# A change to a kernel

A Trainium2 kernel in raw Bass. Each change is traced through the code before it is run; then its result is given, and at the end why.

## The inputs

From the reference program:

~~~python
kernel_name = 'mk_early_fusion_d1_tok_img768_r4_2cabc1'
~~~

The reference program's inputs, by name, type and shape:

~~~text
x: float32 [8, 3, 96, 96]
txt: float32 [8, 512, 192]
L0_tok_W: float32 [192, 768]
L0_tok_b: float32 [192]
L0_attn_Wq: float32 [192, 192]
L0_attn_Wk: float32 [192, 192]
L0_attn_Wv: float32 [192, 192]
L0_attn_Wo: float32 [192, 192]
L0_attn_gammas: float32 [3]
L0_attn_gn_weight: float32 [192]
L0_attn_gn_bias: float32 [192]
L0_ffn_router_w: float32 [16, 192]
L0_ffn_w1: float32 [192, 3072]
L0_ffn_w2: float32 [3072, 192]
~~~

## The kernel

This version passes the check below. Parts that the changes do not touch are left out, as marked.

~~~python
import math
from contextlib import ExitStack
import concourse.bass as bass
from concourse import mybir
F32 = mybir.dt.float32
F32R = mybir.dt.float32r
ALU = mybir.AluOpType
ACT = mybir.ActivationFunctionType
AX = mybir.AxisListType
P = 128
B = 8
D = 192
IMG = 36
TXT = 512
L = IMG + TXT
NT = -(-L // P)
LAST = L - (NT - 1) * P
HALF = L // 2
H = 3
HD = D // H
# ... lines 21 to 38 left out
TOKENS = B * L
# ... lines 40 to 49 left out
DECAY_L = 127 + L + 1
# ... lines 51 to 72 left out
GN_BANK = 3
# ... lines 74 to 78 left out
LAST_WO = (4, 5, 2)
LAST_GN = {6: 4, 7: 3}
# ... lines 81 to 85 left out
PT_AT = {4: 0, 2: L, 3: L + 3 * P, 1: L + 7 * P, 0: L + 9 * P}
def score_at(hh, I):
    two_banks, third = SCORE_BANKS[hh]
    if I in (2, 3):
        return 512 * third + (I - 2) * (L - 2 * P)
    return 512 * two_banks + {0: 0, 1: L, 4: L + L - P}[I]
def nth(b, per, k):
    return b * per + k
def early_fusion(nc, first_patches, patches, txt, tok_w, tok_b, tok_b_row, gammas, gn_w, gn_b, attn_w, w1, w2, out):
# ... lines 95 to 100 left out
    with ctx:
# ... lines 102 to 130 left out
        gam = sg("gam", [P, H])
        drow = sg("drow", [P, H, DECAY_L])
# ... lines 133 to 137 left out
        both = overlay(
            [("decay", [P, H, L], F32), ("xn", [P, NT, 256], F32),
             ("xa_hi", [P, LX], F32R), ("xa_lo", [P, LX], F32R), ("xb", [P, LX], F32R),
             ("q01_hi", [P, L], F32R), ("q01_lo", [P, L], F32R), ("k01_hi", [P, L], F32R), ("k01_lo", [P, L], F32R),
             ("q2", [P, L], F32R), ("k2_hi", [P, L], F32R), ("k2_lo", [P, L], F32R),
# ... lines 143 to 152 left out
        pt = sb("pt", [P, L + 10 * P])
# ... lines 154 to 156 left out
        (ot0, ot1), (out_a, out_r, x2_raw) = overlay(
            [("ot0", [P, 2, L], F32), ("ot1", [P, 2, L], F32)],
# ... lines 159 to 169 left out
        y = sb("y", [P, 3, L], F32R)
# ... lines 171 to 175 left out
        neg_half, zeros = sb("neg_half", [P, NT]), sb("zeros", [P, NT])
# ... lines 177 to 183 left out
        squares, gmean = sb("squares", [P, L]), sb("gmean", [P, 2])
# ... lines 185 to 191 left out
        decay_rows = nc.dram_tensor("decay_rows", [H, P * DECAY_L], F32).ap()
# ... lines 193 to 196 left out
        ld_aw, ld_pat, ld_gam, ld_gn = [sem("ld_aw0"), sem("ld_aw1")], [sem("ld_pat0"), sem("ld_pat1"), sem("ld_pat2")], sem("ld_gam"), sem("ld_gn")
# ... lines 198 to 200 left out
        decay_built, decay_stored, ld_decay = sem("decay_built"), sem("decay_stored"), sem("ld_decay")
# ... lines 202 to 215 left out
        first_normed = sem("first_normed")
        x2t_done, x2_hi, x2_lo = sem("x2t_done"), sem("x2_hi"), sem("x2_lo")
        lg_done, l_sub, l_exp = sem("lg_done"), sem("l_sub"), sem("l_exp")
        comb_ready, ct_done, ct_copied, ct_stored = sem("comb_ready"), sem("ct_done"), sem("ct_copied"), sem("ct_stored")
        tick = {n: sem(f"tick_{n}") for n in ("dve", "pool", "pe")}
        ld_w1, ld_w2, w1_split = sem("ld_w1"), [sem("ld_w2_0"), sem("ld_w2_1")], sem("w1_split")
        rw_ready, w2_split = sem("rw_ready"), sem("w2_split")
        ld_gate = [sem(f"ld_gate{i}") for i in range(4)]
        up_done, gelu_done, gated, act_hi_ready, act_lo_ready = sem("up_done"), sem("gelu_done"), sem("gated"), sem("act_hi_ready"), sem("act_lo_ready")
        down_done, sums_read, out_ready = sem("down_done"), sem("sums_read"), sem("out_ready")
        main_done, main_ready = sem("main_done"), sem("main_ready")
        out_stored, ld_rb = [sem(f"out_stored{i}") for i in range(2)], [sem(f"ld_rb{i}") for i in range(2)]
        xn2_turned, x2_stored, ld_x2, ct_turned = sem("xn2_turned"), sem("x2_stored"), [sem("ld_x2_0"), sem("ld_x2_1")], sem("ct_turned")
        lg_turned, lg_placed = sem("lg_turned"), sem("lg_placed")
        h_stored, ld_res = sem("h_stored"), [sem(f"ld_res{i}") for i in range(3)]
        block = ctx.enter_context(nc.Block())
        def apart(eng, name):
            eng.sem_inc(tick[name], 1)
        def iterations(body):
            for b in range(B):
                body(b, tail=b > 0, later=b > 1, more=b < B - 1, ahead=b < B - 2)
        LB = B - 1
        STEPS = NTT * NW
        def tokens(ap, b, I):
            return ap[:rows(I), bass.ds(b, 1), I, :].rearrange("p a d -> p (a d)")
        @block.sync
        def _(sp):
            def load_h(b0, b1, s):
                src = txt[b0:b1]
                sp.dma_start(h[IMG:P, b0:b1, 0, :], src[:, 0:P - IMG, :].rearrange("b p d -> p b d")).then_inc(s, 16)
                for I in range(1, NT - 1):
                    lo = I * P - IMG
                    sp.dma_start(h[:, b0:b1, I, :], src[:, lo:lo + P, :].rearrange("b p d -> p b d")).then_inc(s, 16)
                sp.dma_start(h[0:LAST, b0:b1, NT - 1, :], src[:, TXT - LAST:TXT, :].rearrange("b p d -> p b d")).then_inc(s, 16)
            sp.dma_start(pat[:, :, 0:IMG], first_patches).then_inc(ld_pat[0], 16)
            for i in range(2):
                part = slice(i * KT // 2, (i + 1) * KT // 2)
                sp.dma_start(tokw[:, part, :], tok_w[:, part, :]).then_inc(ld_pat[i], 16)
            sp.dma_start(tokb_row[:, :], tok_b_row.partition_broadcast(IMG)).then_inc(ld_bias, 16)
            load_h(0, 1, ld_h0)
            sp.dma_start(pat[:, :, IMG:B * IMG], patches).then_inc(ld_pat[2], 16)
            sp.dma_start(tokb[:, :], tok_b).then_inc(ld_pat[2], 16)
            sp.dma_start(aw_raw[:, :, 0:QK_W], attn_w[:, :, 0:QK_W]).then_inc(ld_aw[0], 16)
# ... lines 259 to 265 stand in the diff
            sp.dma_start(decay[:, :, :], shifted[:, :, 0:L]).then_inc(ld_decay, 16)
            load_h(1, 2, ld_h1)
            sp.dma_start(w1_raw, w1[:, :, 0:W1_SHARE]).then_inc(ld_w1, 16)
            load_h(2, B, ld_h)
            def store_ct(t):
                n = width(t)
                cols = comb_dram[:, FROM[t]:FROM[t] + n]
                if t < BY_BLOCKS:
                    sp.wait_ge(ct_copied, t + 1)
                    sp.dma_start(cols, ct[:, 0:n]).then_inc(ct_stored, 16)
                    return
                sp.wait_ge(ct_turned, t - BY_BLOCKS + 1)
                dst = cols.rearrange("e (g i c) -> i e g c", g=segs(t), c=BLOCK)
                for i in range(ct_dmas(t)):
                    src = ct_t[i * BLOCK:i * BLOCK + E, 0:segs(t) * BLOCK].rearrange("e (g c) -> e g c", c=BLOCK)
                    sp.dma_start(dst[i], src).then_inc(ct_stored, 16)
            def x2_rows(t):
                return x2_dram[0:D * width(t)].rearrange("(d n) -> d n", d=D)
            def store_x2(t):
                g = segs(t)
                sp.wait_ge(xn2_turned, t - BY_BLOCKS + 1)
                dst = x2_rows(t).rearrange("(j f) (g i c) -> i f g j c", f=BLOCK, g=g, c=BLOCK)
                for i in range(width(t) // g // BLOCK):
                    src = xn2_t[i * BLOCK:(i + 1) * BLOCK, 0:g, :].rearrange("f g (j c) -> f g j c", c=BLOCK)
                    sp.dma_start(dst[i], src).then_inc(x2_stored, 16)
            def load_x2(t):
                n = width(t)
                sp.wait_ge(x2_stored, 16 * sum(width(u) // segs(u) // BLOCK for u in range(BY_BLOCKS, t + 1)))
                sp.dma_start(x2_raw[:, 0, 0:n], x2_rows(t)[0:P, :]).then_inc(ld_x2[0], 16)
                for p0 in (0, HD):
                    sp.dma_start(x2_raw[p0:p0 + HD, 1, 0:n], x2_rows(t)[P:D, :]).then_inc(ld_x2[1], 16)
            def place_logits(t):
                sp.wait_ge(lg_turned, t - BY_BLOCKS + 1)
                n = width(t) // segs(t) // BLOCK
                for i in range(n):
                    src = lg_t[:, 0:width(t)].rearrange("c (g i e) -> c i g e", g=segs(t), e=BLOCK)[:, i, :, :]
                    sp.dma_start(lg[i * BLOCK:(i + 1) * BLOCK, 0:segs(t), :], src).then_inc(lg_placed, 16)
            def block_views(rows_, t):
                by_block = rows_[FROM[t]:FROM[t] + width(t), :].rearrange("(m c) (j f) -> j c m f", c=BLOCK, f=BLOCK)
                for j in range(OUT_DMAS):
                    part, q = divmod(j, P // BLOCK)
                    mine = rb[t % 2][q * BLOCK:(q + 1) * BLOCK, part, 0:width(t)]
                    yield by_block[j], mine.rearrange("c (m f) -> c m f", f=BLOCK)
# ... lines 309 to 313 left out
            def store_h(u):
                sp.wait_ge(wo_added, nth(u, 3, 3))
                dst = h_dram[bass.ds(u * L, L), :]
                src = h[:, bass.ds(u, 1), :, :].rearrange("p a t d -> p (a t) d")
                sp.dma_start(dst[0:(NT - 1) * P, :].rearrange("(t p) d -> p t d", p=P), src[:, 0:NT - 1, :]).then_inc(h_stored, 16)
                sp.dma_start(dst[(NT - 1) * P:L, :], src[0:LAST, NT - 1, :]).then_inc(h_stored, 16)
# ... lines 320 to 383 left out
            sp.wait_ge(h_stored, 32 * B)
            load_rb(0)
            for t in range(1, NTT):
                nxt = t + 1 < NTT
                sp.wait_ge(ct_stored, ct_after(t))
                gates(t, 0, 8)
                if nxt:
                    store_x2(t + 1)
                gates(t, 8, 10)
                if nxt:
                    load_x2(t + 1)
                gates(t, 10, 14)
                if nxt:
                    place_logits(t + 1)
                store_out(t - 1)
                if t + 2 < NTT:
                    load_res(t + 2)
                load_rb(t)
                gates(t, 14, 16)
                if nxt:
                    store_ct(t + 1)
            store_last()
            for i in range(2):
                sp.wait_ge(out_stored[i], 16 * OUT_DMAS * len(range(i, NTT, 2)))
        @block.gpsimd
        def _(pool):
            pool.memset(ident[:, :], 0.0)
            pool.drain()
            pool.affine_select(out=ident[:, :], in_=ident[:, :], compare_op=ALU.not_equal, fill=1.0,
                               base=0, pattern=[[-1, P]], channel_multiplier=1).then_inc(consts, 1)
            pool.memset(zeros[:, :], 0.0)
            pool.memset(neg_half[:, :], -0.5).then_inc(consts, 1)
            for t in (0, 1):
                pool.memset(sc[t][:, :], NEG)
                pool.memset(pr[t][:, OFF[NT - 1]:], 0.0)
            pool.drain()
            for t in (0, 1):
                for I in range(1, NT):
                    at = OFF[I] + WIDTH[I] - (NT - 1)
                    last = pool.memset(sc[t][:, at:at + I], 0.0)
            last.then_inc(consts, 1)
            pool.memset(head_mean[:, :], 0.0)
# ... lines 426 to 431 stand in the diff
                pool.tensor_tensor(rs[:, :], ve[:, :], neg_half[:, 0:n], ALU.pow)
                pool.tensor_tensor(nmean[:, :], zeros[:, 0:n], m2[:, :, 0], ALU.subtract)
                pool.drain()
                pool.tensor_tensor(nmean[:, :], nmean[:, :], rs[:, :], ALU.mult).then_inc(ready, 1)
            def twice(normed, n, dst, ready):
                pool.wait_ge(normed, n)
                apart(pool, "pool")
                pool.tensor_copy(dst[:, :, D:256], dst[:, :, P:D]).then_inc(ready, 1)
            def norm_next(b):
                pool.drain()
                pool.wait_ge(xt_done, nth(b - 1, 2, 2))
                apart(pool, "pool")
                for I in range(NT):
                    r = rows(I)
                    pool.tensor_scalar(xn[:r, I, 0:D], tokens(h, b, I), rstd[:r, I:I + 1], nmr[:r, I:I + 1], ALU.mult, ALU.add)
                pool.drain()
                pool.tensor_copy(xn[:, :, D:256], xn[:, :, P:D]).then_inc(xn_ready, 1)
            def halve_w1(b):
                pool.wait_ge(ld_w1, nth(b, 16, 16))
                pool.wait_ge(probs_ready, nth(b, H, 2))
                apart(pool, "pool")
                if isinstance(b, int) and b == 0:
                    pool.wait_ge(aw_lo_ready, 2)
                    pool.wait_ge(embt_copied, 5)
                    pool.wait_ge(ld_decay, 16)
                cols = bass.ds(b * W1_SHARE, W1_SHARE)
                for c in range(2):
                    pool.tensor_copy(w1_hi[:, c, cols], w1_raw[:, c, :])
                pool.drain()
                for c in range(2):
                    last = pool.tensor_tensor(w1_lo[:, c, cols], w1_raw[:, c, :], w1_hi[:, c, cols], ALU.subtract)
                last.then_inc(w1_split, 1)
            rstd_of(0, ln1_var, rstd, mv, veps, nmr, ln1_rstd)
            pool.wait_ge(ld_gn, 32)
            def gn_coefficients(t):
                pool.wait_ge(gn_read, nth(t, 1, 1))
                if t == LB:
                    pool.wait_ge(y_hi, nth(LB - 1, 2, 2))
                apart(pool, "pool")
                pool.tensor_tensor(gmean[:, :], gtot[:, :, 0], gtot[:, :, 1], ALU.add)
                pool.drain()
                pool.tensor_tensor(gsquare[:, :], gmean[:, :], gmean[:, :], ALU.mult)
                pool.drain()
# ... lines 475 to 478 left out
                pool.tensor_tensor(grstd[:, :], gvar[:, :], neg_half[:, 0:2], ALU.pow)
                pool.drain()
                pool.tensor_tensor(gscale[:, :], grstd[:, :], gnw[:, :], ALU.mult)
                pool.drain()
                pool.tensor_tensor(gsub[:, :], gmean[:, :], gscale[:, :], ALU.mult)
                pool.drain()
                pool.tensor_tensor(gshift[:, :], gnb[:, :], gsub[:, :], ALU.subtract).then_inc(y_coeff, 1)
            def y_values(t):
# ... lines 487 to 490 left out
                for i, r in enumerate(Y_ROWS):
                    pool.drain()
                    pool.tensor_scalar(o[:r, i, :], o[:r, i, :], gscale[:r, i:i + 1], gshift[:r, i:i + 1], ALU.mult, ALU.add)
# ... lines 494 to 504 left out
            def split_w2(p):
                part, raw = slice(p * W2_PART, (p + 1) * W2_PART), w2_raw[p % 2]
                pool.wait_ge(ld_w2[p % 2], 16 * (p // 2 + 1))
                if p == 0:
                    pool.wait_ge(probs_ready, nth(LB, H, H))
# ... lines 510 to 546 left out
        def _(sc_eng):
# ... lines 548 to 550 left out
            a.dma_start(gam[:, :], gammas.partition_broadcast(P)).then_inc(ld_gam, 16)
# ... lines 552 to 563 left out
            def second_norm(t, half=None):
                n = segs(t)
                r = width(t) // n
                which = range(n) if half is None else (range(2), range(2, n))[half]
                if 0 in which:
                    a.wait_ge(ln2_rstd, t + 1)
                for g in which:
                    last = a.activation(xn2[:r, g, 0:D], res[t % 3][:r, g, :], ACT.Identity, bias=nmrb[:r, g:g + 1],
                                        scale=rstdb[:r, g:g + 1])
                if n - 1 in which:
                    last.then_inc(ln2_normed, 1)
# ... lines 575 to 600 left out
            def exps(b, hh, tiles=range(NT)):
                s = hh % 2
                if hh == 0 and not (isinstance(b, int) and b == 0):
                    a.wait_ge(pt_done, nth(b - 1, 4 * H, 4 * H))
                for I in tiles:
                    if I == 0:
                        a.wait_ge(nm_ready, nth(b, 2 * H, 2 * hh + 1))
                    elif I == 1:
                        a.wait_ge(nm_ready, nth(b, 2 * H, 2 * hh + 2))
# ... lines 610 to 616 left out
            def pt_copy(b, hh, groups=(0, 1, 2, 3), banks=None):
                for g in groups:
                    bank = (banks or PT_BANKS[hh])[g]
                    a.wait_ge(pt_done, nth(b, 4 * H, 4 * hh + g + 1))
# ... lines 621 to 642 left out
            def square(t, i):
                r = Y_ROWS[i]
                a.wait_ge(o_copied, nth(t, 3, i + 2))
                last = a.activation(squares[:r, :], ot[t % 2][:r, i, :], ACT.Square, accum_out=gsums[t % 2][:r, i, 2:3])
                if i:
                    last.then_inc(gn_part, 1)
            def gn_totals(t, bank=GN_BANK):
                a.wait_ge(gn_sum, nth(t, 1, 1))
                if t:
                    a.wait_ge(y_coeff, nth(t - 1, 1, 1))
                copy(gtot[:, :, :], ps[:, bank, GN_AT:GN_AT + 6].rearrange("p (i k) -> p i k", i=2)).then_inc(gn_read, 1)
# ... lines 654 to 656 left out
            def y_round(t, i):
                if i == 0:
                    a.wait_ge(y_coeff, nth(t, 1, 1))
                    a.wait_ge(wo_done, nth(t - 1, 3, 3))
                y_of((y01_hi, y2)[i], t, i)
            def y_whole(t, i):
                y_of(ot[t % 2][:, i, :], t, i).then_inc(y_hi, 1)
# ... lines 664 to 683 left out
            def body(b, tail, later, more, ahead):
# ... lines 685 to 693 left out
                if tail:
                    pt_copy(t, 2, (2, 3))
                a.wait_ge(qk_hi, nth(b, 5, 4))
                copy(k2_hi[0:HD, :], k2_hi[HD:P, :]).then_inc(qk_hi, 1)
                if tail:
                    square(t, 0)
                if not more:
                    second_norm(0)
                exps(b, 0, (0, 1))
                exps(b, 0, (2, 3, 4))
                if not tail:
                    a.wait_ge(emb_done, 3)
                    n = (B - 1) * IMG // 2
                    for i in range(2):
                        cols = slice(IMG + i * n, IMG + (i + 1) * n)
                        last = a.activation(emb[0:HD, 1, cols], ps[i * HD:i * HD + HD, IMG_REST, 0:n], ACT.Identity,
                                            bias=tokb[i * HD:i * HD + HD, 1:2])
                    last.then_inc(emb_copied, 1)
                v_copy(b, (0,))
                exps(b, 1, (0,))
                v_copy(b, (1,))
                exps(b, 1, (1,))
                v_copy(b, (2,))
                exps(b, 1, (2, 3, 4))
                if tail:
                    o_copy(t, 2, O_BANKS[2])
                    square(t, 1)
                pt_copy(b, 0)
                if more:
                    exps(b, 2, (0, 1))
                    pt_copy(b, 1)
                    x_hi(b + 1, 0)
                    o_copy(b, 0, O_BANKS[0])
                    x_hi(b + 1, 1)
                    if tail:
                        gn_totals(t)
                    exps(b, 2, (2, 3, 4))
                else:
                    x2_round(0, 0, LAST_X2[0])
                    exps(b, 2, (0,))
                    pt_copy(b, 1, (0, 1))
                    x2_round(0, 1, LAST_X2[1])
                    pt_copy(b, 1, (2, 3))
# ... lines 737 to 745 stand in the diff
            x_hi(0, 1)
            a.wait_ge(emb_done, 2)
            a.wait_ge(ld_pat[2], 32)
            embedded(emb[:, 0, IMG:B * IMG], ps[:, 0, 0:(B - 1) * IMG], 0).then_inc(emb_copied, 1)
            round_router()
            iterations(body)
            def gelu(j):
                n = width(j // NW)
                a.wait_ge(up_done, j + 1)
                if j >= 3:
                    a.wait_ge(act_lo_ready, j - 2)
                a.activation(act[j % 3][:, 0:n], ps[:, up_bank(j), 0:n], ACT.Gelu_apprx_tanh).then_inc(gelu_done, 1)
            def act_round(j):
                n = width(j // NW)
                a.wait_ge(gated, j + 1)
                if j >= 3:
# ... lines 762 to 793 stand in the diff
                elif k == 17:
                    comb_copy(1)
            def beside(t, k):
                if t + 1 == NTT:
                    return
                if k == 0:
                    second_norm(t + 1, 0)
                elif k == 1:
                    second_norm(t + 1, 1)
                elif k == 9:
                    x2_round(t + 1, 0)
                elif k == 10:
                    x2_round(t + 1, 1)
                elif k == 15:
                    logits_exp(t + 1)
            gelu(0)
            gelu(1)
            pt_copy(LB, 2, (0, 1), LAST_PT2)
            gelu(2)
            pt_copy(LB, 2, (2, 3), LAST_PT2)
            for j in range(STEPS):
                if 1 < j < STEPS - 1:
                    gelu(j + 1)
                act_round(j)
                if j < NW:
                    beside_first(j)
                else:
# ... lines 821 to 837 stand in the diff
                return last
            decay_powers(1, 128)
            dve.memset(mv[:, :, :], 1.0)
            dve.memset(comb[:, :, :], 0.0)
            for t in (0, 1):
                dve.memset(gsums[t][:, :, :], 0.0)
            dve.memset(k2_lo[HD:P, :].bitcast(F32), 0.0)
            dve.memset(xn[:, NT - 1, :], 0.0)
            def weights_lo(i):
                cols = slice(*((0, QK_W), (QK_W, AW))[i])
                dve.wait_ge(aw_hi_ready, i + 1)
                dve.tensor_tensor(aw_lo[:, :, cols], aw_raw[:, :, cols], aw_hi[:, :, cols], ALU.subtract).then_inc(aw_lo_ready, 1)
            def norm_stats(b, s6, m2, ve, signal):
                norm_parts(b, s6)
                dve.drain()
                norm_join(s6, m2, ve, signal)
            def norm_parts(b, s6, tiles=range(NT)):
                for I in tiles:
                    dve.bn_stats(s6[:rows(I), I, :], tokens(h, b, I))
            def norm_join(s6, m2, ve, signal):
                for I in range(NT):
                    dve.bn_aggr(m2[:rows(I), I, :], s6[:rows(I), I, :])
                dve.drain()
                dve.tensor_scalar(ve[:, :], m2[:, :, 1], EPS, None, ALU.add).then_inc(signal, 1)
            def norm_share(b, rs, nmean, rs_ready, dst, normed):
                dve.wait_ge(rs_ready, nth(b, 1, 1))
                for I in range(NT):
                    r = rows(I)
                    for at, f0 in ((0, 0), (D, P)):
                        if at or I < DVE_TILES:
                            last = dve.tensor_scalar(dst[:r, I, at:at + D - f0], tokens(h, b, I)[:, f0:D],
                                                     rs[:r, I:I + 1], nmean[:r, I:I + 1], ALU.mult, ALU.add)
                last.then_inc(normed, 1)
            def image_tokens(i):
                dve.wait_ge(embt_done, i)
                b0, n = (0, 1, 3, 5, 7)[i], (1, 2, 2, 2, 1)[i]
                src = ps[0:IMG, IMG_BANKS[i], 0:n * D].rearrange("p (b d) -> p b d", b=n)
# ... lines 875 to 881 stand in the diff
                              ALU.add).then_inc(embt_copied, 1)
            dve.drain()
# ... lines 884 to 890 stand in the diff
                dve.memset(mx[t][:, :], 0.0)
                dve.memset(row_sum[t][:, :], 1.0)
            dve.memset(mvb[:, :, :], 1.0)
            dve.memset(vepsb[:, :], 1.0)
            for I in range(NT):
                dve.memset(lower_count[:, I:I + 1], float((P - 1) * I))
            def sub(dst, src, hi):
                return dve.tensor_tensor(dst, src, hi, ALU.subtract)
            def two(ap):
                return ap.rearrange("p (a n) -> p a n", a=2)
            def x_ext(b):
                for i, bank in enumerate(X_BANKS):
                    dve.wait_ge(xt_done, nth(b, 2, i + 1))
                    dve.tensor_reduce(ps[:, bank + 1, SUMS:KEY_LAST],
                                      ps[:, bank, :].rearrange("p (t n) -> p t n", n=P), AX.X, ALU.add).then_inc(xt_ext, 1)
            def x_lo(b, chunks=(0, 1)):
                for c in chunks:
                    dve.wait_ge(xt_hi, nth(b, 2, c + 1))
                    at = 512 * X_BANKS[c]
                    if c == 0:
                        sub(xa_lo[:, :], psf[:, at:at + LX], xa_hi[:, :]).then_inc(xt_lo, 1)
                    else:
                        sub(xb[HD:P, :], psf[HD:P, at:at + LX], xb[HD:P, :]).then_inc(xt_lo, 1)
            def qk_rest(b):
                for lo, hi, p0, i, made in ((q01_lo[:, :], q01_hi[:, :], 0, 0, 1), (k01_lo[:, :], k01_hi[:, :], 0, 1, 2),
                                            (q2[HD:P, :], q2[0:HD, :], 0, 2, 3), (k2_lo[0:HD, :], k2_hi[HD:P, :], HD, 2, 4)):
                    dve.wait_ge(qk_hi, nth(b, 5, made))
                    src = ps[p0:p0 + lo.shape[0], QK_BANKS[i]:QK_BANKS[i] + 2, 0:HALF]
                    sub(two(lo), src, two(hi)).then_inc(qk_lo, 1)
            def apply_decay(b, hh):
                s = hh % 2
                for I in TILE_ORDER:
                    r, n = rows(I), L - P * I
                    if hh != 1 and I in (0, 2):
                        dve.wait_ge(s_done, nth(b, 4, hh + 1 + I // 2))
                        apart(dve, "dve")
                    at = score_at(hh, I)
                    dve.tensor_tensor_reduce(out=sc[s][:r, OFF[I]:OFF[I] + n], in0=psf[:r, at:at + n],
                                             in1=decay[:r, hh, 0:n], scale=1.0 / 8, scalar=0.0 if I else NEG,
                                             op0=ALU.mult, op1=ALU.max,
                                             accum_out=mx[s][:r, I:I + 1]).then_inc(decayed, 1)
                    if I in (0, 3):
                        dve.drain()
                        cols = slice(0, 1) if I == 0 else slice(1, NT)
                        dve.tensor_scalar(nm[s][:, cols], mx[s][:, cols], -1.0, None, ALU.mult).then_inc(nm_ready, 1)
            def normalise(b, hh):
                s = hh % 2
                dve.wait_ge(exp_done, nth(b, H, hh + 1))
                dve.tensor_tensor(den[s][:, :], zero_score[s][:, :], lower_count[:, :], ALU.mult)
# ... lines 940 to 944 left out
                for I in range(NT):
                    t = pr[s][:rows(I), OFF[I]:OFF[I] + WIDTH[I]]
                    last = dve.tensor_scalar(t, t, inv_den[s][:rows(I), I:I + 1], None, ALU.mult)
                last.then_inc(probs_ready, 1)
            def y_rest(t, parts=(0, 1)):
                for i in parts:
                    lo, hi = ((y01_lo, y01_hi), (y2[HD:P, :], y2))[i]
                    dve.wait_ge(y_hi, nth(t, 2, i + 1))
                    sub(lo, ot[t % 2][:Y_ROWS[i], i, :], hi[:Y_ROWS[i], :]).then_inc(y_lo, 1)
            def add_attention(t, banks, parts=(0, 1, 2)):
                for i in parts:
                    bank, t0, n = banks[i], 2 * i, (2, 2, 1)[i]
                    r = P if n == 2 else LAST
                    dve.wait_ge(wo_done, nth(t, 3, i + 1))
                    dst = h[:r, bass.ds(t, 1), t0:t0 + n, :].rearrange("p a t d -> p (a t) d")
                    src = ps[:r, bank, 0:256 * n].rearrange("p (t d) -> p t d", t=n)[:, :, 0:D]
                    dve.tensor_tensor(dst, src, dst, ALU.add).then_inc(wo_added, 1)
                dve.drain()
            def second_norm(t):
                n = segs(t)
                r = width(t) // n
                dve.wait_ge(ld_res[t % 3], 16 * (t // 3 + 1))
                if t == 1:
                    dve.wait_ge(ln2_normed, 1)
                second_part(t, 0)
                second_part(t, 1)
                second_part(t, 2)
# ... lines 972 to 1027 left out
            def router_weights(t):
# ... lines 1029 to 1034 left out
                dve.tensor_tensor(chosen[:r, 0:n, :], left[:r, 0:n, :], lexp[:r, 0:n, :], ALU.mult)
                dve.drain()
                dve.tensor_tensor(comb[:r, 0:n, 0:E], chosen[:r, 0:n, :], wide(tinv[:r, 0:n]), ALU.mult).then_inc(comb_ready, 1)
# ... lines 1038 to 1052 left out
            def body(b, tail, later, more, ahead):
# ... lines 1054 to 1083 left out
                if later:
                    add_attention(b - 2, WO_BANKS)
# ... lines 1086 to 1099 left out
                    router_weights(0)
                normalise(b, 2)
                if not more:
                    second_norm(1)
            x_ext(0)
            x_lo(0)
            weights_lo(1)
            iterations(body)
            def weigh(j):
                t, e = j // NW, TILE_E[j % NW]
                n = width(t)
                dve.wait_ge(gelu_done, j + 1)
                dve.wait_ge(ld_gate[e % 4], 16 * (t * (E // 4) + e // 4 + 1))
                dve.tensor_tensor(act[j % 3][:, 0:n], act[j % 3][:, 0:n], gate[e % 4][:, 0:n], ALU.mult).then_inc(gated, 1)
            def act_rest(j):
                n = width(j // NW)
                dve.wait_ge(act_hi_ready, j + 1)
                sub(act_lo[j % 3][:, 0:n], act[j % 3][:, 0:n], act_hi[j % 3][:, 0:n]).then_inc(act_lo_ready, 1)
            def turn_out(t, parts=(0, 1, 2)):
                n, bank = width(t), down_banks(t)
                for i in parts:
                    if i == 0:
                        dve.wait_ge(main_done, t + 1)
                        dve.transpose(out_a[:, 0:n], ps[:, bank, 0:n])
                    elif i == 1:
                        dve.wait_ge(down_done, nth(t, NW, NW))
                        dve.transpose(out_r[0:HD, 0:n], ps[0:HD, bank + 1, 0:n])
                    else:
                        dve.transpose(out_t[0:HD, 0:n], ps[HD:P, bank + 1, 0:n]).then_inc(sums_read, 1)
            def add_out(t, parts=(0, 1, 2)):
                n, kept = width(t), rb[t % 2]
                for i in parts:
                    if i == 0:
                        dve.drain()
                        dve.tensor_tensor(out_r[0:HD, 0:n], out_r[0:HD, 0:n], out_t[0:HD, 0:n], ALU.add)
                    elif i == 1:
                        dve.wait_ge(ld_rb[t % 2], 16 * OUT_DMAS * (t // 2 + 1))
                        last = dve.tensor_tensor(kept[:, 0, 0:n], out_a[:, 0:n], kept[:, 0, 0:n], ALU.add)
                        if t == NTT - 1:
                            last.then_inc(main_ready, 1)
                    else:
                        dve.drain()
                        dve.tensor_tensor(kept[0:HD, 1, 0:n], out_r[0:HD, 0:n], kept[0:HD, 1, 0:n], ALU.add).then_inc(out_ready, 1)
# ... lines 1143 to 1169 stand in the diff
                elif k in (7, 8):
                    add_out(t - 1, (k - 7,))
                elif k == 11:
                    add_out(t - 1, (2,))
                if 20 <= k < 23 and t + 2 < NTT:
                    second_part(t + 2, k - 20)
                if t + 1 == NTT:
                    return
                if k in (2, 3):
                    turn_x2(t + 1, k - 2)
                elif k == 9:
                    x2_rest(t + 1, 0)
                elif k == 10:
                    x2_rest(t + 1, 1)
                elif k == 12:
                    turn_logits(t + 1)
                elif k == 15:
                    router_shift(t + 1)
                elif k == 16:
                    router_top(t + 1)
                elif k == 17:
                    router_left(t + 1)
                elif k == 18:
                    router_weights(t + 1)
                elif k == 19:
                    turn_comb(t + 1)
            weigh(0)
            for j in range(STEPS):
                if j + 1 < STEPS:
                    weigh(j + 1)
                act_rest(j)
                if j < NW:
                    beside_first(j)
                else:
                    beside(*divmod(j, NW))
            turn_out(NTT - 1, (0,))
            dve.drain()
            add_out(NTT - 1, (1,))
            turn_out(NTT - 1, (1, 2))
            add_out(NTT - 1, (0, 2))
        @block.tensor
        def _(pe):
            def mm(dst, w, x, start, stop):
# ... lines 1213 to 1249 left out
            def x_transpose(b):
# ... lines 1251 to 1256 left out
                for c in range(2):
                    if c == 0 and b >= 3:
                        pe.wait_ge(wo_added, nth(b - 3, 3, 3))
                    if c == 1 and b:
                        pe.wait_ge(pt_copied, nth(b - 1, 4 * H, 4 + 1))
# ... lines 1262 to 1265 left out
            def qk(b, tail):
                for i in range(3):
# ... lines 1268 to 1270 left out
                    if i == 0 and tail:
                        pe.wait_ge(o_copied, nth(b - 1, 3, 1))
                        pe.wait_ge(pt_copied, nth(b - 1, 4 * H, 4 * 2))
# ... lines 1274 to 1281 left out
            def values(b):
                ah, al, bh, bl = weights(QK_W, QK_W + V_W)
                for bank, t0, n in V_BANKS:
                    pe.wait_ge(decayed, nth(b, NT * H, NT + 3 if n == 2 else NT))
# ... lines 1286 to 1292 left out
            def score_parts(hh, I):
                at = score_at(hh, I)
                cuts = (0, 512, L) if I == 0 else (I * P, L)
                return [(psf[:rows(I), at + m0 - I * P:at + m1 - I * P], m0, m1) for m0, m1 in zip(cuts, cuts[1:])]
            def scores_pair(b, tail):
# ... lines 1298 to 1300 left out
                if tail:
                    pe.wait_ge(o_copied, nth(b - 1, 3, 2))
                    pe.wait_ge(pt_copied, nth(b - 1, 4 * H, 2 * 4 + 2))
                passes = ((q01_hi, k01_hi), (q01_hi, k01_lo), (q01_lo, k01_hi))
                for I in TILE_ORDER:
                    if I == 2:
                        pe.wait_ge(qk_lo, nth(b, 4, 4))
                        if tail:
                            pe.wait_ge(pt_copied, nth(b - 1, 4 * H, 3 * 4))
# ... lines 1310 to 1317 left out
            def scores_third(b):
                pe.wait_ge(decayed, nth(b, NT * H, 3))
# ... lines 1320 to 1343 left out
            def probs_transpose(b, hh, groups=(0, 1, 2, 3), banks=None):
# ... lines 1345 to 1348 left out
                for g in groups:
                    bank = (banks or PT_BANKS[hh])[g]
                    if g == 0:
                        pe.wait_ge(probs_ready, nth(b, H, hh + 1))
# ... lines 1353 to 1366 left out
            def attend(b, hh, bank):
                c = slice(hh * HD, hh * HD + HD)
                for J, copied in ((4, 2), (2, 2), (3, 3), (1, 4), (0, 4)):
                    pe.wait_ge(pt_copied, nth(b, 4 * H, 4 * hh + copied))
# ... lines 1371 to 1432 left out
            def body(b, tail, later, more, ahead):
# ... lines 1434 to 1452 left out
                pe.wait_ge(decayed, nth(b, NT * H, 2 * NT))
# ... lines 1454 to 1465 left out
                pe.wait_ge(decayed, nth(b, NT * H, 2 * NT + 3))
                probs_transpose(b, 0, (1, 2))
                pe.wait_ge(decayed, nth(b, NT * H, 3 * NT))
                probs_transpose(b, 0, (3,))
                if not more:
                    pe.wait_ge(pt_copied, nth(b, 4 * H, 2))
# ... lines 1472 to 1482 left out
                if tail:
                    pe.wait_ge(o_copied, nth(t, 3, 3))
                probs_transpose(b, 1, (3,))
                if more:
                    x_transpose(b + 1)
                    attend(b, 1, O_BANKS[1])
                else:
                    logits(0, LAST_X2[1])
                    pe.wait_ge(pt_copied, nth(b, 4 * H, 4 + 3))
                    attend(b, 1, LAST_O[1])
                    pe.wait_ge(o_copied, nth(b, 3, 1))
                if tail:
                    gn_sums(t, GN_BANK if more else LAST_GN[t])
                if not more:
                    up(0)
                    comb_transpose(0, LAST_X2[1])
                    up(1)
            x_transpose(0)
            embed(0, 0, IMG, B * IMG, (KT - 1,)).then_inc(emb_done, 1)
            iterations(body)
            def down(j):
                t, k = divmod(j, NW)
                n, bank = width(t), down_banks(t)
                pe.wait_ge(act_lo_ready, j + 1)
                if t == 0 and k % W2_PART == 0:
                    pe.wait_ge(w2_split, k // W2_PART + 1)
                if j == 0:
                    pe.wait_ge(ct_copied, 1)
                if j == NW:
                    pe.wait_ge(wo_added, nth(LB, 3, 3))
                if t >= 2 and k == 0:
                    pe.wait_ge(sums_read, t - 1)
                first, last_k = k == 0, k == NW - 1
                hi, lo = act_hi[j % 3][:, 0:n], act_lo[j % 3][:, 0:n]
                mm(ps[:, bank, 0:n], w2_hi[:, k, :], hi, first, False)
                mm(ps[:, bank, 0:n], w2_lo[:, k, :], hi, False, False)
                main = mm(ps[:, bank, 0:n], w2_hi[:, k, :], lo, False, last_k)
                if last_k:
                    main.then_inc(main_done, 1)
                mm(ps[:, bank + 1, 0:n], w2_r[:, k, :], hi, first, False)
                mm(ps[:, bank + 1, 0:n], w2_r[:, k, :], lo, False, last_k).then_inc(down_done, 1)
            def beside_first(k):
# ... lines 1525 to 1540 stand in the diff
                    comb_transpose(1)
            def beside(t, k):
                if k == 11 and t + 1 < NTT:
                    logits(t + 1)
            pe.wait_ge(gn_read, nth(LB - 1, 1, 1))
            probs_transpose(LB, 2, (0, 1), LAST_PT2)
            up(2)
            pe.wait_ge(pt_copied, nth(LB, 4 * H, 2 * 4 + 2))
            probs_transpose(LB, 2, (2, 3), LAST_PT2)
            up(3)
            attend(LB, 2, LAST_O[2])
            for j in range(STEPS):
                if 0 < j < STEPS - 3:
                    up(j + 3)
                if j < NW:
                    beside_first(j)
                down(j)
                if j >= NW:
                    beside(*divmod(j, NW))
DVE_TILES = 2
GN_AT = 256
def _stack(np, wt):
    return np.ascontiguousarray(np.stack([wt[0:128], np.concatenate([wt[128:192], wt[128:192]])], axis=1))
def kernel(x, txt, L0_tok_W, L0_tok_b, L0_attn_Wq, L0_attn_Wk, L0_attn_Wv, L0_attn_Wo, L0_attn_gammas,
           L0_attn_gn_weight, L0_attn_gn_bias, L0_ffn_router_w, L0_ffn_w1, L0_ffn_w2):
    import concourse.bacc as bacc
    import numpy as np
    from concourse.bass_utils import run_bass_kernel_spmd
    f = lambda t: np.asarray(t)
    img = f(x).reshape(B, 3, 6, 16, 6, 16).transpose(1, 3, 5, 0, 2, 4).reshape(KT, P, B * IMG)
    wq, wk, wv, wo, wr = f(L0_attn_Wq).T, f(L0_attn_Wk).T, f(L0_attn_Wv).T, f(L0_attn_Wo).T, f(L0_ffn_router_w).T
    q2, k2 = wq[:, 128:], wk[:, 128:]
    attn = np.concatenate([wq[:, 0:128], wk[:, 0:128], q2, k2, wv, wo, wr], axis=1)
    w2 = f(L0_ffn_w2).reshape(NW, P, D).transpose(1, 0, 2)
    def columns(vec):
        return np.stack([vec[0:128], np.concatenate([vec[128:192], vec[128:192]])], axis=1)
    arrays = {
        "first_patches": img.transpose(1, 0, 2)[:, :, 0:IMG],
        "patches": img.transpose(1, 0, 2)[:, :, IMG:],
        "txt": f(txt),
        "tok_w": f(L0_tok_W).T.reshape(KT, P, D).transpose(1, 0, 2),
        "tok_b": columns(f(L0_tok_b)),
        "tok_b_row": f(L0_tok_b),
# ... lines 1584 to 1593 left out
    out = nc.dram_tensor("out", (B, L, D), F32, kind="ExternalOutput").ap()
# ... lines 1595 to 1597 left out
~~~

## The check

Each version is built for the chip and then run in the instruction-level simulator with its race detector on. The run must end, and the outputs must be finite and agree with the reference within bounds. A version can fail by a data race, a semaphore race, a deadlock, NaN or inf, wrong values, a read of memory that it has not written, or a refusal by the build. The simulator fills memory that was never written with NaN and refuses most reads of bytes that still belong to an earlier tile.

## Change 1, to the kernel above

~~~diff
--- before.py
+++ after.py
@@ -259,7 +259,7 @@
             sp.dma_start(aw_raw[:, :, QK_W:AW], attn_w[:, :, QK_W:AW]).then_inc(ld_aw[1], 16)
             sp.dma_start(gnw[:, :], gn_w).then_inc(ld_gn, 16)
             sp.dma_start(gnb[:, :], gn_b).then_inc(ld_gn, 16)
-            sp.wait_ge(decay_built, 1)
+            sp.wait_ge(decay_built, 2)
             sp.dma_start(decay_rows.rearrange("h (p l) -> p h l", l=DECAY_L), drow[:, :, :]).then_inc(decay_stored, 16)
             sp.wait_ge(decay_stored, 16)
             shifted = decay_rows[:, 127:127 + P * (DECAY_L - 1)].rearrange("h (p l) -> p h l", l=DECAY_L - 1)
@@ -426,6 +426,20 @@
             pool.drain()
             pool.memset(head_mean[0:HD, 0:HD], 1.0 / (HD * L))
             pool.memset(head_mean[HD:P, HD:P], 1.0 / (HD * L))
+            pool.drain()
+            pool.memset(drow[:, 2, 0:P - 1], 0.0)
+            pool.memset(drow[:, 2, 127 + L:DECAY_L], 0.0)
+            pool.memset(drow[:, 2, 127:128], 1.0)
+            pool.wait_ge(ld_gam, 16)
+            pool.tensor_copy(drow[:, 2, 128:129], gam[:, 2:3])
+            n = 1
+            while n < L - 1:
+                m = min(n, L - 1 - n)
+                pool.drain()
+                last = pool.tensor_scalar(drow[:, 2, 128 + n:128 + n + m], drow[:, 2, 128:128 + m],
+                                          drow[:, 2, 127 + n:128 + n], None, ALU.mult)
+                n += m
+            last.then_inc(decay_built, 1)
             pool.drain()
             def rstd_of(b, var_sem, rs, m2, ve, nmean, ready, n=NT):
                 pool.wait_ge(var_sem, nth(b, 1, 1))
@@ -737,9 +751,10 @@
                     o_copy(b, 0, LAST_O[0])
                     logits_exp(0)
                     exps(b, 2, (1, 2, 3, 4))
+                    gn_totals(t, LAST_GN[t])
+                    a.activation(squares[:, 0:1], neg_half[:, 0:1], ACT.Gelu_apprx_tanh)
                     comb_copy(0, LAST_X2[1])
                     o_copy(b, 1, LAST_O[1])
-                    gn_totals(t, LAST_GN[t])
             norm_apply(0, rstd, nmr, ln1_rstd, xn, first_normed, range(DVE_TILES, NT))
             weights_hi(1)
             x_hi(0, 0)
@@ -762,32 +777,33 @@
                     a.wait_ge(down_done, j - 2)
                 copy(act_hi[j % 3][:, 0:n], act[j % 3][:, 0:n]).then_inc(act_hi_ready, 1)
             def beside_first(k):
-                if k == 3:
-                    y_round(LB - 1, 0)
-                    y_whole(LB - 1, 0)
-                elif k == 0:
+                if k == 0:
                     square(LB, 0)
                 elif k == 2:
                     o_copy(LB, 2, LAST_O[2])
+                elif k == 3:
                     square(LB, 1)
+                    y_round(LB - 1, 0)
                 elif k == 4:
+                    y_whole(LB - 1, 0)
+                elif k == 5:
+                    second_norm(1, 0)
                     y_round(LB - 1, 1)
-                    y_whole(LB - 1, 1)
                 elif k == 6:
                     gn_totals(LB, LAST_GN[LB])
-                elif k == 5:
-                    second_norm(1, 0)
+                    y_whole(LB - 1, 1)
                 elif k == 7:
                     second_norm(1, 1)
                 elif k == 8:
                     x2_round(1, 0)
                 elif k == 9:
                     y_round(LB, 0)
-                    y_whole(LB, 0)
                 elif k == 10:
                     x2_round(1, 1)
+                    y_whole(LB, 0)
                 elif k == 11:
                     y_round(LB, 1)
+                elif k == 12:
                     y_whole(LB, 1)
                 elif k == 13:
                     logits_exp(1)
@@ -821,17 +837,17 @@
                     beside(*divmod(j, NW))
         @block.vector
         def _(dve):
-            dve.memset(drow[:, :, 0:P - 1], 0.0)
-            dve.memset(drow[:, :, 127 + L:DECAY_L], 0.0)
-            dve.memset(drow[:, :, 127:128], 1.0)
+            dve.memset(drow[:, 0:2, 0:P - 1], 0.0)
+            dve.memset(drow[:, 0:2, 127 + L:DECAY_L], 0.0)
+            dve.memset(drow[:, 0:2, 127:128], 1.0)
             dve.wait_ge(ld_gam, 16)
-            for hh in range(H):
+            for hh in range(2):
                 dve.tensor_copy(drow[:, hh, 128:129], gam[:, hh:hh + 1])
             def decay_powers(n, end):
                 while n < end:
                     m = min(n, L - 1 - n)
                     dve.drain()
-                    for hh in range(H):
+                    for hh in range(2):
                         last = dve.tensor_scalar(drow[:, hh, 128 + n:128 + n + m], drow[:, hh, 128:128 + m],
                                                  drow[:, hh, 127 + n:128 + n], None, ALU.mult)
                     n += m
@@ -875,7 +891,6 @@
                 dve.tensor_copy(h[0:IMG, b0:b0 + n, 0, :], src).then_inc(embt_copied, 1)
             dve.wait_ge(ld_h0, 16 * NT)
             norm_parts(0, st6, range(1, NT))
-            decay_powers(128, 256)
             dve.wait_ge(emb_done, 1)
             dve.wait_ge(ld_bias, 16)
             dve.tensor_tensor(h[0:IMG, 0:1, 0, :].rearrange("p b d -> p (b d)"), ps[0:IMG, IMG_BANKS[0], 0:D], tokb_row[:, :],
@@ -884,7 +899,7 @@
             norm_parts(0, st6, (0,))
             dve.drain()
             norm_join(st6, mv, veps, ln1_var)
-            decay_powers(256, L - 1).then_inc(decay_built, 1)
+            decay_powers(128, L - 1).then_inc(decay_built, 1)
             norm_share(0, rstd, nmr, ln1_rstd, xn, first_normed)
             weights_lo(0)
             for t in (0, 1):
@@ -1143,27 +1158,29 @@
             def beside_first(k):
                 if k >= 20 and k < 23:
                     second_part(2, k - 20)
-                if k == 4:
+                if k == 5:
                     y_rest(LB - 1, (0,))
-                elif k == 5:
+                elif k == 7:
                     y_rest(LB - 1, (1,))
-                elif k == 7:
-                    add_attention(LB - 1, LAST_WO)
                 elif k == 8:
                     x2_rest(1, 0)
+                elif k == 9:
+                    add_attention(LB - 1, LAST_WO)
                 elif k == 10:
                     x2_rest(1, 1)
+                elif k == 11:
                     y_rest(LB, (0,))
                 elif k == 12:
-                    y_rest(LB, (1,))
                     router_shift(1)
                 elif k == 13:
                     router_top(1)
+                    y_rest(LB, (1,))
                 elif k == 14:
                     router_left(1)
-                    add_attention(LB, LAST_WO)
                 elif k == 15:
                     router_weights(1)
+                elif k == 16:
+                    add_attention(LB, LAST_WO)
             def beside(t, k):
                 if k in (4, 5, 6):
                     turn_out(t - 1, (k - 4,))
@@ -1525,16 +1542,15 @@
                 if k == 5:
                     pe.wait_ge(o_copied, nth(LB, 3, 2))
                     gn_sums(LB, LAST_GN[LB])
-                elif k == 6:
+                elif k == 8:
                     pe.wait_ge(o_copied, nth(LB, 3, 3))
                     project(LB - 1, LAST_WO)
-                elif k == 8:
                     x2_transpose(1, 0)
                 elif k == 10:
                     x2_transpose(1, 1)
                 elif k == 12:
                     logits(1)
-                elif k == 13:
+                elif k == 15:
                     pe.wait_ge(wo_added, nth(LB - 1, 3, 3))
                     project(LB, LAST_WO)
                 elif k == 16:
~~~

### Trace

1. Hunks in order:
- SP: `decay_built` wait goes from 1 to 2.
- Pool: builds head 2 of `drow` and increments `decay_built`.
- ACT body, last batch: `gn_totals(6, LAST_GN[6])` (bank 4) moves ahead of `comb_copy(0)` and `o_copy(7, 1)`. A one-column Gelu writes `squares`.
- ACT `beside_first`: `square`, `y_round` and `y_whole` are spread over steps 3 to 12.
- DVE: `drow` covers heads 0 and 1 only, and the 128..256 power stage joins the final one.
- DVE `beside_first`: `y_rest` at 5, 7, 11, 13; `add_attention` at 9 and 16.
- PE `beside_first`: `project(6)` moves from 6 to 8, and `project(7)` from 13 to 15.

2. `drow` on Pool. L = 548 and DECAY_L = 676. The memsets cover columns 0..126, 675 and 127; the copy fills 128. The loop runs n = 1, 2, 4, ..., 256, then n = 512 with m = 547 - 512 = 35, writing 640..674. All of 0..675 is written. At n = 1 the scalar is column 128; at n = 64 it is column 191, the last one written by the n = 32 trip (160..191). At n = 512 it is column 639. Each trip opens with `pool.drain()`, the first one closing the copy. Every access stays in its own partition, so no Q7 core reads another core's output. `gam` is covered by `pool.wait_ge(ld_gam, 16)`, and ACT issues that load on its own. Operands are F32 in SBUF, legal for Pool.

3. `drow` on DVE. `decay_powers(1, 128)` ends with n = 128 and column 255 written. `decay_powers(128, L - 1)` runs n = 128, 256, 512 with a drain before each. Did the removed call supply a drain that `norm_join` needs? `norm_parts(0, st6, (0,))` is followed by `dve.drain()` before the join, and a drain precedes that last `norm_parts` too. Nothing is lost.

4. `decay_built` now has two incrementers of 1 each, and the printed wait asks for 2. One increment alone cannot meet it, so both builders are complete before the store. The DVE heads' last write carries its increment; so does Pool's. Pool's `ln1_rstd` work for batch 0 is only delayed, and it depends on nothing behind the decay load.

5. Moved `gn_totals(6)`. It waits `gn_sum` 7. PE reaches `gn_sums(6, 4)` after `logits(0)`, `pt_copied` 4+3 of batch 7, `attend(7, 1)` and `o_copied` 22. ACT has issued `pt_copy(b, 1, (2, 3))` and `o_copy(b, 0)` earlier. Could `gn_sums` want `o_copied` 23 internally? In the `more` path ACT runs `gn_totals(t)` with no printed `o_copy(b, 1)` before it, and the same function is used; the body of `gn_sums` is left out, but this order argues against such a wait.

6. What did `gn_read` 7 imply before? PE does `pe.wait_ge(gn_read, nth(LB - 1, 1, 1))` ahead of `probs_transpose(LB, 2, (0, 1), LAST_PT2)`. Formerly this also proved `comb_copy(0)` and `o_copy(7, 1)` complete; now it does not. A race arises if the LAST_PT2 banks of groups 0 and 1 hold either source. That table is left out. The printed waits name other reuses explicitly: `ct_copied` 1 before `down(0)`, and `o_copied` 23 before `gn_sums(7)` in bank 3. That points to the bank-4 read as the reason for this wait, but does not prove it.

7. The Gelu line. `neg_half` was written by Pool before its `ln1_rstd` result, which ACT has already waited for. `squares` has full extent in `square(t, 0)`, and no printed line reads `squares`. The value is finite.

8. `y` for batch 6. ACT step 3 runs `y_round(6, 0)` on `y_coeff` 7 and `wo_done` 18. Step 4 gives `y_hi` 13, step 6 gives 14. DVE waits 13 at step 5 and 14 at step 7. `y_whole` still follows the `y_round` of its own part, so `ot` is rounded from its old value first. DVE then subtracts the rounded part.

9. Coefficients for batch 7. `square(7, 1)` at ACT step 3 feeds `gn_sums(7)` at PE step 5, then ACT step 6. Pool's `gn_coefficients(7)` waits `gn_read` 8 and `y_hi` 14; the latter is issued later in the same ACT step, with no wait on Pool between. `gscale` is therefore not overwritten under batch 6's last use.

10. Cycle around step 8. PE `project(6)` needs `y_lo` 14 from DVE step 7, which needs only `weigh(8)`, `act_rest(7)` and ACT step 6. ACT's `y_round(7, 0)` at step 9 needs `wo_done` 21 from PE step 8; `gelu(10)` before it needs `up(10)`, issued at PE step 7. DVE step 8 waits on `x2_rest(1, 0)`, fed by PE step 8 after the project. No printed cycle.

11. Does `x2_transpose(1, 0)` at step 8 meet unread banks 4, 5, 2? `add_attention(6)` now comes at DVE step 9, after `x2_rest(1, 0)`. A hidden `wo_added` wait there would deadlock, and a shared bank would race. The transposes at 8 and 10, logits at 12 and comb at 16 fit a single spare bank, bank 3, which `gn_totals(7)` vacates at step 6. The definition is left out. A shared bank would likewise race for `comb_transpose(1)` at 16 against `add_attention(7)` at 16.

12. Batch 7 tail. `y_hi` 15 at ACT 10 serves DVE 11; 16 at ACT 12 serves DVE 13. PE 15 waits `wo_added` 21 from DVE 9, then `project(7)`; DVE 16 reads `wo_done` 24. The batch-7 `y01_hi` write follows `wo_done` 21, so `project(6)` has finished reading it. `down(24)` still waits `wo_added` 24, met eight steps earlier.

13. SP's `store_h` waits `wo_added` 21 and 24, which now come at DVE steps 9 and 16 instead of 7 and 14. By then `weigh(10)` and `weigh(17)` must have their gates. Where SP places `store_h` among the `gates` calls of the first tile is left out; a store placed too early would block those gates.

14. No printed line yields a fault. The riskiest new access is `probs_transpose(LB, 2, ...)` after the weakened `gn_read`; the explicit `ct_copied` and `o_copied` waits for the other banks are what speak for it. Next is the later `add_attention` against SP. The forecast is a pass, with a race or a deadlock in the hidden bank and queue tables as the remaining risk.

Verdict before the run: it passes the check (chance of passing: 77 in 100).

### Result

The version passed the check.

## Why change 1 passed

A near version failed with a data race:

~~~text
RaceCondition: Serialization hazard (Pool instruction with Q7 core 0 writing SBUF partitions 64-79 then Pool instruction with Q7 core 4 writing SBUF partitions 64-79): the earlier instruction is Pool instruction #24 and engine Pool is only synchronized with Pool instructions through #22 when the current instruction issues; two Q7 cores both reading, or both writing, the same 16 SBUF partitions at the same time can corrupt data and hang the Pool engine (seen on trn2 hardware). Make the Pool engine wait for the earlier instruction's completion before it issues the current one.
Earlier instruction:
[cut]
~~~

From that version to this one:

~~~diff
--- before.py
+++ after.py
@@ -427,4 +427,5 @@
             pool.memset(head_mean[0:HD, 0:HD], 1.0 / (HD * L))
             pool.memset(head_mean[HD:P, HD:P], 1.0 / (HD * L))
+            pool.drain()
             pool.memset(drow[:, 2, 0:P - 1], 0.0)
             pool.memset(drow[:, 2, 127 + L:DECAY_L], 0.0)
@@ -440,4 +441,5 @@
                 n += m
             last.then_inc(decay_built, 1)
+            pool.drain()
             def rstd_of(b, var_sem, rs, m2, ve, nmean, ready, n=NT):
                 pool.wait_ge(var_sem, nth(b, 1, 1))
~~~

The easiest place to break is on Pool, where the new head-2 build follows `pool.memset(head_mean[HD:P, HD:P], 1.0 / (HD * L))`. That memset starts at partition 64. Since the Q7 cores are counted from the operand's start, core 0 writes partitions 64-79. The next instruction, `pool.memset(drow[:, 2, 0:P - 1], 0.0)`, starts at 0, so its core 4 writes the same 64-79. The buffers differ, but the partitions coincide.

The added `pool.drain()` between them keeps this right. The near version lacked it. Its message names exactly core 0, then core 4, both writing 64-79, with Pool synchronized only through #22. Instruction #24 is therefore likely the `head_mean[HD:P, HD:P]` memset, and the current one likely the first `drow` memset.

The deciding rule is in the message: two cores must not both write the same 16 partitions at once. The Trainium skill's GPSIMD page supports it by saying that consecutive Pool instructions are no barrier between cores. In the kernel before the change, the drain that directly followed the `head_mean` memsets did this work.

The second drain that the near version lacked follows the power loop. The message does not concern it.

The trace in hindsight. The forecast was right, but the real risk was never examined. Step 2 tested only `drow` against itself and only reads: "so no Q7 core reads another core's output". It never set the first `drow` memset beside the `head_mean[HD:P, HD:P]` memset, where core 4 and core 0 both write 64-79.

Step 14 is false in "The riskiest new access is `probs_transpose(LB, 2, ...)`": the near run puts it at that Pool pair, closed by the added `pool.drain()`.

Steps 5, 6, 10, 11 and 13 rested partly on left-out lines. Step 12's "`down(24)`" and "eight steps earlier" assume an unprinted `NW`. The pass settles for the simulator the doubts on banks, hidden `wo_added` waits and `store_h` placement. No chip run shows them.

To carry over. When Pool instructions are inserted after one whose operand starts at another partition, recount the Q7 cores from each start and look for a drain or completion wait between the neighbours, even if they write different buffers.
